# A change to a kernel

A Trainium2 kernel in Tile for eight cores. Each change is traced through the code before it is run; then its result is given, and at the end why.

## The inputs

From the reference program:

~~~python
kernel_name = 'mk_cond_seq_d2_seqx_r4_95e627'
~~~

The reference program's inputs, by name, type and shape, before any split over the cores:

~~~text
x: bfloat16 [4, 512, 288]
cond_1152: bfloat16 [4, 288]
L0_cond_w_adaln: bfloat16 [288, 1728]
L0_cond_b_adaln: bfloat16 [1728]
L0_cond_w_qkv: bfloat16 [288, 864]
L0_cond_b_qkv: bfloat16 [864]
L0_cond_w_proj: bfloat16 [288, 288]
L0_cond_b_proj: bfloat16 [288]
L0_cond_w_gate: bfloat16 [288, 4]
L0_cond_w1: bfloat16 [4, 288, 1152]
L0_cond_b1: bfloat16 [4, 1152]
L0_cond_w2: bfloat16 [4, 1152, 288]
L0_cond_b2: bfloat16 [4, 288]
L1_cond_P: bfloat16 [288, 64]
L1_cond_W: bfloat16 [2016, 288]
L1_cond_b: bfloat16 [2016]
~~~

## The kernel

This version passes the check below.

~~~python
import concourse.bass as bass
import concourse.tile as tile
from concourse import mybir
F32 = mybir.dt.float32
BF = mybir.dt.bfloat16
U32 = mybir.dt.uint32
I32 = mybir.dt.int32
ALU = mybir.AluOpType
ACTF = mybir.ActivationFunctionType
AX = mybir.AxisListType
C = 288
NH = 16
HD = 18
NE = 4
HID = 1152
NCHOL = (6, 4)
NSIGN = (14, 6)
WARM1 = 12
CUT = 6
NSQ = 5
def input_shard_spec():
    return {
        "x": (("core_a", "core_b"), None, None),
        "cond_1152": (("core_a", "core_b"), None),
    }
def kernel(tc, ins, outs):
    nc = tc.nc
    pid = nc.partition_id()
    half = pid % 2
    x = ins["x"]
    cond = ins["cond_1152"]
    w_ad, b_ad = ins["L0_cond_w_adaln"], ins["L0_cond_b_adaln"]
    w_qkv, b_qkv = ins["L0_cond_w_qkv"], ins["L0_cond_b_qkv"]
    w_proj, b_proj = ins["L0_cond_w_proj"], ins["L0_cond_b_proj"]
    w_gate = ins["L0_cond_w_gate"]
    w1, b1, w2, b2 = ins["L0_cond_w1"], ins["L0_cond_b1"], ins["L0_cond_w2"], ins["L0_cond_b2"]
    P, W, bW = ins["L1_cond_P"], ins["L1_cond_W"], ins["L1_cond_b"]
    out = outs[0]
    V, A, G, T, SY = nc.vector, nc.scalar, nc.gpsimd, nc.tensor, nc.sync
    from contextlib import ExitStack
    with ExitStack() as st:
        cp = st.enter_context(tc.sbuf_pool(name="const", bufs=1))
        wk = st.enter_context(tc.sbuf_pool(name="work", bufs=2))
        ptp = st.enter_context(tc.sbuf_pool(name="pt", bufs=6))
        hp = st.enter_context(tc.sbuf_pool(name="hmid", bufs=2))
        psS = st.enter_context(tc.psum_pool(name="psS", bufs=2))
        psA = st.enter_context(tc.psum_pool(name="psA", bufs=1))
        psO = st.enter_context(tc.psum_pool(name="psO", bufs=1))
        psQ = st.enter_context(tc.psum_pool(name="psQ", bufs=1))
        psE = st.enter_context(tc.psum_pool(name="psE", bufs=1))
        dp = st.enter_context(tc.tile_pool(name="dram", bufs=1, space=bass.MemoryType.DRAM))
        def S_tile(shape, dt, name):
            return psS.tile(shape, dt, name=name, tag="S")
        def A_tile(shape, dt, name):
            return psA.tile(shape, dt, name=name, tag="A")
        _cache = {}
        def one(shape, dt=F32, name=None):
            if name not in _cache:
                _cache[name] = cp.tile(shape, dt, name=name)
            return _cache[name]
        def O_tile(shape, dt, name):
            return psO.tile(shape, dt, name=name, tag="O")
        def E_tile(shape, dt, name):
            return psE.tile(shape, dt, name=name, tag="E")
        x_sb = one([128, 4, C], BF, "x_sb")
        xin = x[0, :, :]
        wad = one([97, 3, 6 * C], BF, "wad")
        wad_src = w_ad.rearrange("(c p) n -> p c n", p=96)
        c_col = one([96, 3], BF, "c_col")
        c_bc = one([128, C], BF, "c_bc")
        wq_sb = one([128, 2, 3 * C], BF, "wq_sb")
        wq3 = one([128, 2, 72], BF, "wq3")
        wv3 = one([32, C], BF, "wv3")
        brow = one([1, 3 * C], BF, "brow")
        p_sb = one([96, 3, 64], BF, "p_sb")
        wq_src = w_qkv[0:256, :].rearrange("(c p) n -> p c n", p=128)
        A.dma_start(out=x_sb[:, 0:2, :], in_=xin[bass.ds(half * 256, 256), :].rearrange("(t p) c -> p t c", p=128))
        A.dma_start(out=x_sb[:, 2:4, :], in_=xin[bass.ds((1 - half) * 256, 256), :].rearrange("(t p) c -> p t c", p=128))
        SY.dma_start(out=c_col[:], in_=cond.rearrange("o (c p) -> p (o c)", p=96), allow_slow_non_contiguous=True)
        SY.dma_start(out=p_sb[:], in_=P.rearrange("(c p) d -> p c d", p=96))
        SY.dma_start(out=wad[0:96, :, 0:576], in_=wad_src[:, :, 0:576])
        SY.dma_start(out=wad[96:97, 2, :], in_=b_ad[None, :])
        SY.dma_start(out=brow[:], in_=b_qkv[None, :])
        SY.dma_start(out=wq_sb[:, :, 0:576], in_=wq_src[:, :, 0:576])
        for j in range(4):
            SY.dma_start(out=wq3[32 * j:32 * j + 32, :, :],
                         in_=w_qkv[256:288, 0:576].rearrange("p (k n) -> p k n", k=2)[:, :, 72 * j:72 * j + 72])
        SY.dma_start(out=wq_sb[:, :, 576:864], in_=wq_src[:, :, 576:864])
        SY.dma_start(out=wv3[:], in_=w_qkv[256:288, 576:864])
        bv_bc = one([128, C], BF, "bv_bc")
        SY.dma_start(out=bv_bc[:], in_=b_qkv[None, 576:864].to_broadcast([128, C]))
        SY.dma_start(out=c_bc[:], in_=cond[0:1, :].to_broadcast([128, C]))
        w_sb = one([126, 16, C], BF, "w_sb")
        SY.dma_start(out=w_sb[:], in_=W.rearrange("(p c) k -> p c k", p=126))
        bW_sb = one([126, 16], BF, "bW_sb")
        SY.dma_start(out=bW_sb[:], in_=bW.rearrange("(p c) -> p c", p=126))
        SY.dma_start(out=wad[0:96, :, 576:], in_=wad_src[:, :, 576:])
        wp_sb = one([96, 3, C], BF, "wp_sb")
        SY.dma_start(out=wp_sb[:], in_=w_proj.rearrange("(g p) c -> p g c", p=96))
        bp_row = one([1, C], BF, "bp_row")
        SY.dma_start(out=bp_row[:], in_=b_proj[None, :])
        wg_sb = one([128, 3, NE], BF, "wg_sb")
        SY.dma_start(out=wg_sb[:, 0:2, :], in_=w_gate[0:256, :].rearrange("(c p) e -> p c e", p=128))
        SY.dma_start(out=wg_sb[0:32, 2, :], in_=w_gate[256:288, :])
        w1_sb = one([128, NE, 2, HID], BF, "w1_sb")
        w1c = one([128, NE, 3, 128], BF, "w1c")
        w2_sb = one([128, NE, 9, C], BF, "w2_sb")
        b1_row = one([36, 128], BF, "b1_row")
        SY.dma_start(out=b1_row[:], in_=b1.rearrange("e (t p) -> (e t) p", p=128))
        b2_sb = one([NE, C], BF, "b2_sb")
        SY.dma_start(out=b2_sb[:], in_=b2[:, :])
        w1c_src = w1[:, 256:288, :].rearrange("e p (t c) -> p e t c", c=128)
        for rg, ts in ((0, (0, 2)), (1, (1, 3)), (2, (4, 6)), (3, (5, 7))):
            for sl, t in enumerate(ts):
                SY.dma_start(out=w1c[32 * rg:32 * rg + 32, :, sl, :], in_=w1c_src[:, :, t, :])
        SY.dma_start(out=w1c[0:32, :, 2, :], in_=w1c_src[:, :, 8, :])
        def load_experts(es):
            for e in es:
                SY.dma_start(out=w1_sb[:, e], in_=w1[e, 0:256, :].rearrange("(c p) h -> p c h", p=128))
                SY.dma_start(out=w2_sb[:, e], in_=w2[e].rearrange("(t p) c -> p t c", p=128))
        load_experts((0, 1))
        idb = one([128, 128], BF, "idb")
        G.memset(idb[:], 0.0)
        G.affine_select(out=idb[:], in_=idb[:], compare_op=ALU.not_equal, fill=1.0, base=0, pattern=[[-1, 128]], channel_multiplier=1)
        ones = one([128, 128], BF, "ones")
        V.memset(ones[:], 1.0)
        onef = one([128, 1], F32, "onef")
        V.memset(onef[:], 1.0)
        mhalf = one([128, 4], F32, "mhalf")
        V.memset(mhalf[:], -0.5)
        econ = one([128, 2], F32, "econ")
        V.memset(econ[:], 2.718281828459045)
        ok = one([128, 4], F32, "ok")
        V.memset(ok[:], 1.0)
        wqk = one([128, 2, 2, NH, 32], BF, "wqk")
        wqk3 = one([128, 2, 4, 32], BF, "wqk3")
        V.memset(wqk[:], 0.0)
        V.memset(wqk3[:], 0.0)
        va = one([128, 4, NH, HD + 1], BF, "va")
        V.memset(va[:], 1.0)
        bpad = one([1, 2, NH, 32], BF, "bpad")
        G.memset(bpad[:], 0.0)
        G.memset(bpad[:, 1, :, HD:HD + 1], 1.0)
        scol = one([97, 3], BF, "scol")
        V.memset(scol[:], 1.0)
        td = one([1, 1], F32, "td")
        A.activation(td[:], onef[0:1, :], ACTF.Tanh)
        th = one([96, 3], F32, "th")
        A.activation(th[:], c_col[:], ACTF.Tanh, scale=0.5)
        t2 = one([96, 3], F32, "t2")
        def chain_setup():
            idf = one([64, 64], F32, "idf")
            G.memset(idf[:], 0.0)
            G.affine_select(out=idf[:], in_=idf[:], compare_op=ALU.not_equal, fill=1.0, base=0, pattern=[[-1, 64]], channel_multiplier=1)
            nmask = one([64, 2, 64], F32, "nmask")
            G.memset(nmask[:], 0.0)
            for i in range(2):
                G.affine_select(out=nmask[:, i, :], in_=nmask[:, i, :], compare_op=ALU.is_ge, fill=-1.0, base=0, pattern=[[-1, 64]], channel_multiplier=1)
            g_ps = psQ.tile([64, 64], F32, name="g_ps", tag="Q")
            for c in range(3):
                T.matmul(g_ps[:], lhsT=p_sb[:, c, :], rhs=p_sb[:, c, :], start=(c == 0), stop=(c == 2))
            GI = one([64, 128], F32, "GI")
            V.tensor_copy(out=GI[:, 0:64], in_=g_ps[:])
            V.tensor_copy(out=GI[:, 64:128], in_=idf[:])
            pt_ps = psQ.tile([64, C], BF, name="pt_ps", tag="Q")
            for c in range(3):
                T.transpose(pt_ps[:, c * 96:(c + 1) * 96], p_sb[:, c, :], idb[0:96, 0:96])
            GB = one([64, 128], BF, "GB")
            V.tensor_copy(out=GB[:, 0:64], in_=g_ps[:])
            V.tensor_copy(out=GB[:, 64:128], in_=idf[:])
            pT = one([64, C], F32, "pT")
            V.tensor_copy(out=pT[:], in_=pt_ps[:])
        chain_setup()
        KS = (96, 96, 97)
        def mod_cols(ps, col, v):
            for cc in range(2):
                for k in range(3):
                    T.matmul(ps[:, col + cc:col + cc + 1], lhsT=wad[0:KS[k], k, v * C + cc * 128: v * C + cc * 128 + 128],
                             rhs=scol[0:KS[k], k:k + 1], start=(k == 0), stop=(k == 2))
            for k in range(3):
                for j in range(4):
                    T.matmul(ps[32 * j:32 * j + 32, col + 2:col + 3], lhsT=wad[0:KS[k], k, v * C + 256: v * C + 288],
                             rhs=scol[0:KS[k], k:k + 1], start=(k == 0), stop=(k == 2), tile_position=(0, 32 * j))
        def stats(src, mv, ve, rstd, t0, n):
            for t in range(t0, t0 + n):
                bs = wk.tile([128, 6], F32, name="bs", tag="bs")
                V.bn_stats(out=bs[:], in_=src[:, t, :])
                V.bn_aggr(out=mv[:, t, :], in_=bs[:])
            V.tensor_scalar(out=ve[:, t0:t0 + n], in0=mv[:, t0:t0 + n, 1], scalar1=1e-6, scalar2=None, op0=ALU.add)
            G.tensor_tensor(out=rstd[:, t0:t0 + n], in0=ve[:, t0:t0 + n], in1=mhalf[:, 0:n], op=ALU.pow)
        def normalize(src, xh, mv, rstd, t):
            V.tensor_scalar(out=xh[:, t, 0:256], in0=src[:, t, 0:256], scalar1=mv[:, t, 0:1], scalar2=rstd[:, t:t + 1], op0=ALU.subtract, op1=ALU.mult)
            V.tensor_scalar(out=xh[:, t, 256:384].rearrange("p (r c) -> p r c", r=4),
                            in0=src[:, t, 256:288].unsqueeze(1).to_broadcast([128, 4, 32]),
                            scalar1=mv[:, t, 0:1], scalar2=rstd[:, t:t + 1], op0=ALU.subtract, op1=ALU.mult)
        def modulate(dst, c, ps, m, act):
            if act:
                A.activation(dst[:, c, :], ps, ACTF.Identity, scale=m[:, 3 + c:4 + c], bias=m[:, c:c + 1])
            else:
                V.tensor_scalar(out=dst[:, c, :], in0=ps, scalar1=m[:, 3 + c:4 + c], scalar2=m[:, c:c + 1], op0=ALU.mult, op1=ALU.add)
        xh1 = one([128, 4, 384], BF, "xh1")
        mv1 = one([128, 4, 2], F32, "mv1")
        ve1 = one([128, 4], F32, "ve1")
        rstd1 = one([128, 4], F32, "rstd1")
        m1 = one([128, 6], F32, "m1")
        bcol = one([128, 8], F32, "bcol")
        xmT = one([128, 3, 512], BF, "xmT")
        with tc.manual_schedule(engines={mybir.EngineType.DVE}):
            stats(x_sb, mv1, ve1, rstd1, 0, 2)
            stats(x_sb, mv1, ve1, rstd1, 2, 2)
            V.scalar_tensor_tensor(out=t2[:], in0=th[:], scalar=1.0, in1=c_col[:], op0=ALU.add, op1=ALU.mult)
            V.tensor_scalar(out=scol[0:96, :], in0=t2[:], scalar1=0.5, scalar2=None, op0=ALU.mult)
            normalize(x_sb, xh1, mv1, rstd1, 0)
            normalize(x_sb, xh1, mv1, rstd1, 1)
            m1_ps = A_tile([128, 6], F32, "m1_ps")
            mod_cols(m1_ps, 0, 0)
            mod_cols(m1_ps, 3, 1)
            V.tensor_copy(out=bpad[:, :, :, 0:HD], in_=brow[:, 0:576].rearrange("p (k h d) -> p k h d", k=2, d=HD))
            normalize(x_sb, xh1, mv1, rstd1, 2)
            V.tensor_copy(out=m1[:, 0:3], in_=m1_ps[:, 0:3])
            V.tensor_scalar(out=m1[:, 3:6], in0=m1_ps[:, 3:6], scalar1=1.0, scalar2=None, op0=ALU.add)
            normalize(x_sb, xh1, mv1, rstd1, 3)
            tp = S_tile([128, 4, 512], BF, "tp1")
            for t in range(4):
                for c in range(3):
                    T.transpose(tp[:, c, t * 128:(t + 1) * 128], xh1[:, t, c * 128:(c + 1) * 128], idb[:])
            bc_ps = A_tile([128, 8], F32, "bc_ps")
            for k in range(2):
                for g in range(4):
                    T.matmul(bc_ps[:, k * 4 + g:k * 4 + g + 1], lhsT=bpad[0:1, k, 4 * g:4 * g + 4, :].rearrange("p h d -> p (h d)"),
                             rhs=ones[0:1, 0:1], start=True, stop=True)
            V.tensor_copy(out=bcol[:], in_=bc_ps[:])
            V.tensor_copy(out=wqk3[:, :, :, 0:HD], in_=wq3[:].rearrange("p k (h d) -> p k h d", d=HD))
            for c in range(3):
                modulate(xmT, c, tp[:, c, :], m1, c == 1)
        for c in range(2):
            G.tensor_copy(out=wqk[:, c, :, :, 0:HD], in_=wq_sb[:, c, 0:576].rearrange("p (k h d) -> p k h d", k=2, d=HD))
        kT = one([128, 4, 512], BF, "kT")
        qT = one([128, 4, 256], BF, "qT")
        def qk_proj(pr, k, n, dst):
            ks = S_tile([128, 2, 512], F32, "ks")
            for b in range(2):
                g = 2 * pr + b
                for c in range(2):
                    T.matmul(ks[:, b, 0:n], lhsT=wqk[:, c, k, 4 * g:4 * g + 4, :].rearrange("p h d -> p (h d)"), rhs=xmT[:, c, 0:n], start=(c == 0), stop=False)
            for b in range(2):
                g = 2 * pr + b
                r = slice(32 * g, 32 * g + 32)
                T.matmul(ks[:, b, 0:n], lhsT=wqk3[r, k, :, :].rearrange("p h d -> p (h d)"), rhs=xmT[r, 2, 0:n], start=False, stop=True, tile_position=(32 * g, 0))
            for b in range(2):
                g = 2 * pr + b
                if b == 0 or pr == 1:
                    V.tensor_scalar(out=dst[:, g, :], in0=ks[:, b, 0:n], scalar1=bcol[:, 4 * k + g:4 * k + g + 1], scalar2=None, op0=ALU.add)
                else:
                    A.activation(dst[:, g, :], ks[:, b, 0:n], ACTF.Identity, bias=bcol[:, 4 * k + g:4 * k + g + 1])
        qk_proj(0, 1, 512, kT)
        qk_proj(0, 0, 256, qT)
        for t in range(4):
            vs = (A_tile if t % 2 else O_tile)([128, C], F32, "vs")
            for c in range(2):
                T.matmul(vs[:], lhsT=xmT[:, c, t * 128:(t + 1) * 128], rhs=wq_sb[:, c, 576:864], start=(c == 0), stop=False)
            T.matmul(vs[:], lhsT=xmT[0:32, 2, t * 128:(t + 1) * 128], rhs=wv3[:], start=False, stop=True)
            V.tensor_tensor(out=va[:, t, :, 0:HD], in0=vs[:].rearrange("p (h d) -> p h d", d=HD), in1=bv_bc[:].rearrange("p (h d) -> p h d", d=HD), op=ALU.add)
        qk_proj(1, 1, 512, kT)
        qk_proj(1, 0, 256, qT)
        SCALE = HD ** -0.5
        wpg = one([96, 3, C], BF, "wpg")
        bpg = one([1, C], BF, "bpg")
        def true_max():
            mxs = one([128, 2, NH], F32, "mxs")
            for t in range(2):
                for h in range(NH):
                    r = slice(32 * (h % 4), 32 * (h % 4) + 32)
                    sq = S_tile([128, 512], F32, "sq")
                    T.matmul(sq[:], lhsT=qT[r, h // 4, t * 128:(t + 1) * 128], rhs=kT[r, h // 4, :], start=True, stop=True, tile_position=(32 * (h % 4), 0))
                    V.tensor_reduce(out=mxs[:, t, h:h + 1], in_=sq[:], axis=AX.X, op=ALU.max)
            nm = one([128, 2, NH], BF, "nm")
            V.tensor_scalar(out=nm[:], in0=mxs[:], scalar1=-1.0, scalar2=None, op0=ALU.mult)
            nmT = one([NH, 256], BF, "nmT")
            np_ = A_tile([NH, 256], BF, "nm_ps")
            for t in range(2):
                T.transpose(np_[:, t * 128:(t + 1) * 128], nm[:, t, :], idb[:])
            V.tensor_copy(out=nmT[:], in_=np_[:])
            for h in range(NH):
                p0 = 32 * (h % 4) + HD
                SY.dma_start(out=qT[p0:p0 + 1, h // 4, :], in_=nmT[h:h + 1, :])
        x2 = [one([128, 1, C], F32, "x2_%d" % t) for t in range(2)]
        def att_steps(robust):
            ops = [None, None]
            steps = [(t, g, hh) for t in range(2) for g in range(4) for hh in range(2)]
            pts = {}
            def scores(i):
                t, g, hh = steps[i]
                sp = S_tile([128, 2, 512], F32, "sp")
                for kc in range(4):
                    for b in range(2):
                        j = 2 * hh + b
                        r = slice(32 * j, 32 * j + 32)
                        T.matmul(sp[:, b, kc * 128:(kc + 1) * 128], lhsT=kT[r, g, kc * 128:(kc + 1) * 128], rhs=qT[r, g, t * 128:t * 128 + 128], start=True, stop=True, tile_position=(32 * j, 0))
                pt = ptp.tile([128, 2, 512], BF, name="pt", tag="pt")
                A.activation(pt[:], sp[:], ACTF.Exp, scale=SCALE)
                pts[i] = pt
            def weigh(i):
                t, g, hh = steps[i]
                if i % 8 == 0:
                    ops[t] = O_tile([128, NH, HD + 1], F32, "op%d" % t)
                for b in range(2):
                    h = 4 * g + 2 * hh + b
                    for kc in range(4):
                        T.matmul(ops[t][:, h, :], lhsT=pts[i][:, b, kc * 128:kc * 128 + 128], rhs=va[:, kc, h, :],
                                 start=(i % 8 == 0 and b == 0 and kc == 0), stop=(i % 8 == 7 and b == 1 and kc == 3))
            scores(0)
            scores(1)
            for i in range(16):
                if i + 2 < 16:
                    scores(i + 2)
                weigh(i)
                if i == 7:
                    post(ops[0], 0, robust)
            if not robust:
                gd = one([1, 1], BF, "gd")
                A.activation(gd[:], pts[15][0:1, 0, 0:1], ACTF.Gelu_apprx_tanh)
            post(ops[1], 1, robust)
        def post(op, t, robust):
            rl = wk.tile([128, NH], F32, name="rl", tag="rl")
            V.reciprocal(out=rl[:], in_=op[:, :, HD])
            ob = wk.tile([128, C], BF, name="ob", tag="ob")
            V.tensor_tensor(out=ob[:].rearrange("p (h d) -> p h d", d=HD), in0=op[:, :, 0:HD], in1=rl[:].unsqueeze(2).to_broadcast([128, NH, HD]), op=ALU.mult)
            if not robust:
                l = one([128, 2, NH], F32, "l")
                V.tensor_copy(out=l[:, t, :], in_=op[:, :, HD])
            ot_ps = A_tile([96, 3, 128], BF, "ot_ps")
            for c in range(3):
                T.transpose(ot_ps[:, c, :], ob[:, c * 96:(c + 1) * 96], idb[:])
            oT = wk.tile([96, 3, 128], BF, name="oT", tag="oT")
            V.tensor_copy(out=oT[:], in_=ot_ps[:])
            yp = A_tile([128, C], F32, "yp")
            for c in range(3):
                T.matmul(yp[:], lhsT=oT[:, c, :], rhs=wpg[:, c, :], start=(c == 0), stop=False)
            T.matmul(yp[:], lhsT=ones[0:1, 0:128], rhs=bpg[:], start=False, stop=True)
            V.tensor_tensor(out=x2[t][:, 0, :], in0=yp[:], in1=x_sb[:, t, :], op=ALU.add)
            ln2(t)
            gates(t)
        def softmax_ok():
            l = one([128, 2, NH], F32, "l")
            lo = one([128, 2, NH], F32, "lo")
            V.tensor_scalar(out=lo[:], in0=l[:], scalar1=1e-30, scalar2=None, op0=ALU.is_gt)
            V.scalar_tensor_tensor(out=lo[:], in0=l[:], scalar=1e30, in1=lo[:], op0=ALU.is_lt, op1=ALU.mult)
            ls = one([128, 1], F32, "ls")
            V.tensor_reduce(out=ls[:], in_=lo[:], axis=AX.XY, op=ALU.add)
            V.tensor_scalar(out=ok[:, 0:1], in0=ls[:], scalar1=2.0 * NH - 0.5, scalar2=None, op0=ALU.is_gt)
        def mod_row(v, name):
            ps = E_tile([128, C], F32, name + "_ps")
            for k in range(3):
                T.matmul(ps[:], lhsT=scol[0:KS[k], k:k + 1].to_broadcast([KS[k], 128]), rhs=wad[0:KS[k], k, v * C:(v + 1) * C], start=(k == 0), stop=(k == 2))
            t = one([128, C], F32, name)
            V.tensor_copy(out=t[:], in_=ps[:])
            return t
        def prep():
            gm = mod_row(2, "gm")
            G.tensor_tensor(out=wpg[:], in0=wp_sb[:], in1=gm[0:96, :].unsqueeze(1).to_broadcast([96, 3, C]), op=ALU.mult)
            G.tensor_tensor(out=bpg[:], in0=bp_row[:], in1=gm[0:1, :], op=ALU.mult)
            m2_ps = E_tile([128, 6], F32, "m2_ps")
            mod_cols(m2_ps, 0, 3)
            mod_cols(m2_ps, 3, 4)
            m2 = one([128, 6], F32, "m2")
            V.tensor_copy(out=m2[:, 0:3], in_=m2_ps[:, 0:3])
            V.tensor_scalar(out=m2[:, 3:6], in0=m2_ps[:, 3:6], scalar1=1.0, scalar2=None, op0=ALU.add)
            gl = mod_row(5, "gl")
            b1_ps = E_tile([128, 36], BF, "b1_ps")
            T.transpose(b1_ps[:], b1_row[:], idb[0:36, 0:36])
            b1f = one([128, 36], F32, "b1f")
            V.tensor_copy(out=b1f[:], in_=b1_ps[:])
            return m2, gl, b1f
        xnT = [one([128, 3, 128], BF, "xnT%d" % t) for t in range(2)]
        cw = [one([128, NE], F32, "cw%d" % t) for t in range(2)]
        acc = [one([128, C], F32, "acc%d" % t) for t in range(2)]
        def ln2(t):
            xh2 = wk.tile([128, 1, 384], BF, name="xh2", tag="xh2")
            mv2 = wk.tile([128, 1, 2], F32, name="mv2", tag="mv2")
            ve2 = wk.tile([128, 1], F32, name="ve2", tag="ve2")
            rstd2 = wk.tile([128, 1], F32, name="rstd2", tag="rstd2")
            stats(x2[t], mv2, ve2, rstd2, 0, 1)
            normalize(x2[t], xh2, mv2, rstd2, 0)
            tp = A_tile([128, 3, 128], BF, "tp2")
            for c in range(3):
                T.transpose(tp[:, c, :], xh2[:, 0, c * 128:(c + 1) * 128], idb[:])
            for c in range(3):
                modulate(xnT[t], c, tp[:, c, :], m2, t == 1 and c == 1)
        def gates(t):
            def w(shape, name, dt=F32):
                return wk.tile(shape, dt, name=name, tag=name)
            def b4(ap):
                return ap.to_broadcast([128, NE])
            lg_ps = A_tile([128, NE], F32, "lg_ps")
            for c in range(2):
                T.matmul(lg_ps[:], lhsT=xnT[t][:, c, :], rhs=wg_sb[:, c, :], start=(c == 0), stop=False)
            T.matmul(lg_ps[:], lhsT=xnT[t][0:32, 2, :], rhs=wg_sb[0:32, 2, :], start=False, stop=True)
            lg = w([128, NE], "lg")
            V.tensor_copy(out=lg[:], in_=lg_ps[:])
            mx = w([128, 2], "mx")
            eq = w([128, 2, NE], "eq")
            lg2 = w([128, NE], "lg2")
            V.tensor_reduce(out=mx[:, 0:1], in_=lg[:], axis=AX.X, op=ALU.max)
            V.tensor_tensor(out=eq[:, 0], in0=lg[:], in1=b4(mx[:, 0:1]), op=ALU.is_equal)
            V.scalar_tensor_tensor(out=lg2[:], in0=eq[:, 0], scalar=-1e30, in1=lg[:], op0=ALU.mult, op1=ALU.add)
            V.tensor_reduce(out=mx[:, 1:2], in_=lg2[:], axis=AX.X, op=ALU.max)
            V.tensor_tensor(out=eq[:, 1], in0=lg2[:], in1=b4(mx[:, 1:2]), op=ALU.is_equal)
            dd = w([128, 1], "dd")
            V.tensor_tensor(out=dd[:], in0=mx[:, 1:2], in1=mx[:, 0:1], op=ALU.subtract)
            ed = w([128, 1], "ed")
            G.tensor_tensor(out=ed[:], in0=econ[:, 0:1], in1=dd[:], op=ALU.pow)
            gg = w([128, 2], "gg")
            den = w([128, 1], "den")
            V.tensor_scalar(out=den[:], in0=ed[:], scalar1=1.0, scalar2=None, op0=ALU.add)
            V.reciprocal(out=gg[:, 0:1], in_=den[:])
            V.tensor_tensor(out=gg[:, 1:2], in0=ed[:], in1=gg[:, 0:1], op=ALU.mult)
            cwa = w([128, NE], "cwa")
            V.tensor_scalar(out=cwa[:], in0=eq[:, 0], scalar1=gg[:, 0:1], scalar2=None, op0=ALU.mult)
            V.scalar_tensor_tensor(out=cw[t][:], in0=eq[:, 1], scalar=gg[:, 1:2], in1=cwa[:], op0=ALU.mult, op1=ALU.add)
            cwh = w([128, NE], "cwh", BF)
            V.tensor_copy(out=cwh[:], in_=cw[t][:])
            ct_ps = A_tile([NE, 128], BF, "ct_ps")
            T.transpose(ct_ps[:], cwh[:], idb[:])
            cwT = w([NE, 128], "cwT", BF)
            V.tensor_copy(out=cwT[:], in_=ct_ps[:])
            b2p = A_tile([128, C], F32, "b2p")
            T.matmul(b2p[:], lhsT=cwT[:], rhs=b2_sb[:], start=True, stop=True)
            V.tensor_copy(out=acc[t][:], in_=b2p[:])
        RG = {0: (0, 0), 2: (0, 1), 1: (1, 0), 3: (1, 1), 4: (2, 0), 6: (2, 1), 5: (3, 0), 7: (3, 1), 8: (0, 2)}
        x3 = [one([128, C], F32, "x3_%d" % t) for t in range(2)]
        yb = [one([128, C], F32, "yb%d" % t) for t in range(2)]
        def expert(e, t):
            hT = hp.tile([128, 9, 128], BF, name="hT", tag="hT")
            for t0, n in ((0, 4), (4, 4), (8, 1)):
                hs = S_tile([128, 2, 512], F32, "hs")
                def o(i):
                    return hs[:, i % 2, (i // 2) * 128:(i // 2) * 128 + 128]
                for i in range(n):
                    for c in range(2):
                        T.matmul(o(i), lhsT=w1_sb[:, e, c, (t0 + i) * 128:(t0 + i + 1) * 128], rhs=xnT[t][:, c, :], start=(c == 0 and i < 2), stop=False)
                for i in range(n):
                    rg, sl = RG[t0 + i]
                    r = slice(32 * rg, 32 * rg + 32)
                    T.matmul(o(i), lhsT=w1c[r, e, sl, :], rhs=xnT[t][r, 2, :], start=False, stop=(i >= 2 or n == 1), tile_position=(32 * rg, 0))
                for i in range(n):
                    f = e * 9 + t0 + i
                    A.activation(hT[:, t0 + i, :], o(i), ACTF.Gelu_apprx_tanh, bias=b1f[:, f:f + 1])
            eo = (O_tile if e % 2 else A_tile)([128, C], F32, "eo")
            for k in range(9):
                T.matmul(eo[:], lhsT=hT[:, k, :], rhs=w2_sb[:, e, k, :], start=(k == 0), stop=(k == 8))
            if e < NE - 1:
                V.scalar_tensor_tensor(out=acc[t][:], in0=eo[:], scalar=cw[t][:, e:e + 1], in1=acc[t][:], op0=ALU.mult, op1=ALU.add)
            else:
                tmp = wk.tile([128, C], F32, name="tmp", tag="tmp")
                V.scalar_tensor_tensor(out=tmp[:], in0=eo[:], scalar=cw[t][:, e:e + 1], in1=gl[:], op0=ALU.mult, op1=ALU.mult)
                V.tensor_tensor(out=x3[t][:], in0=tmp[:], in1=yb[t][:], op=ALU.add)
            if e == NE - 2:
                t1_ = wk.tile([128, C], F32, name="t1_", tag="t1_")
                V.tensor_tensor(out=t1_[:], in0=acc[t][:], in1=gl[:], op=ALU.mult)
                V.tensor_tensor(out=yb[t][:], in0=t1_[:], in1=x2[t][:, 0, :], op=ALU.add)
        def skew():
            tb = one([128, C], F32, "tb")
            A.activation(tb[:], c_bc[:], ACTF.Tanh, scale=0.5)
            tb2 = one([128, C], F32, "tb2")
            V.scalar_tensor_tensor(out=tb2[:], in0=tb[:], scalar=1.0, in1=c_bc[:], op0=ALU.add, op1=ALU.mult)
            sbc = one([128, C], F32, "sbc")
            V.tensor_scalar(out=sbc[:], in0=tb2[:], scalar1=0.5, scalar2=None, op0=ALU.mult)
            prod = one([126, 4, C], F32, "prod")
            v_sb = one([126, 16], F32, "v_sb")
            for c in range(16):
                G.tensor_tensor(out=prod[:, c % 4, :], in0=w_sb[:, c, :], in1=sbc[0:126, :], op=ALU.mult)
                V.tensor_reduce(out=v_sb[:, c:c + 1], in_=prod[:, c % 4, :], axis=AX.X, op=ALU.add)
            vb = one([126, 16], F32, "vb")
            V.tensor_tensor(out=vb[:], in0=v_sb[:], in1=bW_sb[:], op=ALU.add)
            vd = dp.tile([2112, 1], F32, name="vd")
            zt = one([1, 96], F32, "zt")
            G.memset(zt[:], 0.0)
            SY.dma_start(out=vd[0:1, :].rearrange("a b -> b a"), in_=zt[:, 0:1])
            SY.dma_start(out=vd[2017:2112, :].rearrange("a b -> b a"), in_=zt[:, 0:95])
            SY.dma_start(out=vd[1:2017, :].rearrange("(p c) o -> p (c o)", p=126), in_=vb[:])
            load_experts((2, 3))
            ii = one([64, 1], F32, "ii")
            G.iota(ii[:], pattern=[[0, 1]], base=0, channel_multiplier=1, allow_small_or_imprecise_dtypes=True)
            i2 = one([64, 1], F32, "i2")
            G.tensor_scalar(out=i2[:], in0=ii[:], scalar1=-0.5, scalar2=62.5, op0=ALU.mult, op1=ALU.add)
            i3 = one([64, 1], F32, "i3")
            G.tensor_tensor(out=i3[:], in0=i2[:], in1=ii[:], op=ALU.mult)
            idx = one([64, 1], U32, "idx")
            G.tensor_copy(out=idx[:], in_=i3[:])
            au = one([64, 64], F32, "au")
            G.indirect_dma_start(out=au[:], out_offset=None, in_=vd[:], in_offset=bass.IndirectOffsetOnAxis(ap=idx[:, 0:1], axis=0))
        T2 = one([96, 3, C], BF, "T2")
        VS = one([64, C], BF, "VS")
        def small(a, b, col, tol, shape):
            d = wk.tile(shape, F32, name="sd", tag="sd%d" % col)
            if b is not None:
                V.tensor_tensor(out=d[:], in0=a, in1=b, op=ALU.subtract)
                a = d[:]
            d2 = wk.tile(shape, F32, name="sd2", tag="se%d" % col)
            r = wk.tile([64, 1], F32, name="sr", tag="sr")
            V.tensor_tensor_reduce(out=d2[:], in0=a, in1=a, scale=1.0, scalar=0.0, op0=ALU.mult, op1=ALU.add, accum_out=r[:])
            V.tensor_scalar(out=ok[0:64, col:col + 1], in0=r[:], scalar1=tol, scalar2=None, op0=ALU.is_lt)
        def basis(robust):
            nchol, nsign = ((0, 64), (0, 64)) if robust else (NCHOL, NSIGN)
            GI, GB, pT, idf, nmask = (one(None, None, n) for n in ("GI", "GB", "pT", "idf", "nmask"))
            junk = one([64, 64], F32, "junk")
            dinv = one([64, 1], F32, "dinv")
            def diag_of(K):
                q = wk.tile([64, 1], F32, name="q", tag="q")
                V.tensor_tensor_reduce(out=junk[:], in0=K, in1=idf[:], scale=1.0, scalar=0.0, op0=ALU.mult, op1=ALU.add, accum_out=q[:])
                return q
            q = diag_of(GI[:, 0:64])
            V.reciprocal(out=dinv[:], in_=q[:])
            KX = GI if robust else GB
            for it in range(sum(nchol)):
                low = it < nchol[0]
                dt = BF if low else F32
                nN = wk.tile([64, 64], dt, name="nN", tag="nN%d" % low)
                V.scalar_tensor_tensor(out=nN[:], in0=KX[:, 0:64], scalar=dinv[:, 0:1], in1=nmask[:, 0, :], op0=ALU.mult, op1=ALU.mult)
                z = psQ.tile([64, 128], F32, name="z", tag="Q")
                T.matmul(z[:], lhsT=nN[:], rhs=KX[:], start=True, stop=True)
                if it > 0:
                    q = diag_of(KX[:, 0:64])
                    V.reciprocal(out=dinv[:], in_=q[:])
                low = it + 1 < nchol[0]
                KXn = wk.tile([64, 128], BF if low else F32, name="KX", tag="KX%d" % low)
                V.tensor_tensor(out=KXn[:], in0=z[:], in1=GI[:], op=ALU.add)
                KXo, KX = KX, KXn
            if not robust:
                small(KX[:, 64:128], KXo[:, 64:128], 1, 1e-6, [64, 64])
            q = diag_of(KX[:, 0:64])
            rs = one([64, 1], F32, "rs")
            G.tensor_tensor(out=rs[:], in0=q[:], in1=mhalf[0:64, 0:1], op=ALU.pow)
            WT = one([64, 64], F32, "WT")
            V.tensor_scalar(out=WT[:], in0=KX[:, 64:128], scalar1=rs[:, 0:1], scalar2=None, op0=ALU.mult)
            w_ps = psQ.tile([64, 64], F32, name="w_ps", tag="Q")
            T.transpose(w_ps[:], WT[:], idf[:])
            Wm = one([64, 64], F32, "Wm")
            V.tensor_copy(out=Wm[:], in_=w_ps[:])
            q1_ps = psQ.tile([64, 2, 64], F32, name="q1_ps", tag="Q")
            T.matmul(q1_ps[:, 0, :], lhsT=pT[:, 0:64], rhs=Wm[:], start=True, stop=True)
            T.matmul(q1_ps[:, 1, :], lhsT=Wm[:], rhs=pT[:, 0:64], start=True, stop=True)
            QQ = one([64, 2, 64], F32, "QQ")
            V.tensor_copy(out=QQ[:], in_=q1_ps[:])
            v0_ps = psQ.tile([64, C], F32, name="v0_ps", tag="Q")
            T.matmul(v0_ps[:], lhsT=Wm[:], rhs=pT[:], start=True, stop=True)
            V0 = one([64, C], F32, "V0")
            V.tensor_copy(out=V0[:], in_=v0_ps[:])
            def sign_d(K):
                q = diag_of(K)
                sg = wk.tile([64, 1], F32, name="sg", tag="sg")
                V.tensor_scalar(out=sg[:], in0=q[:], scalar1=0.0, scalar2=2.0, op0=ALU.is_ge, op1=ALU.mult)
                D = wk.tile([64, 1], F32, name="D", tag="D")
                V.scalar_tensor_tensor(out=D[:], in0=sg[:], scalar=-1.0, in1=q[:], op0=ALU.add, op1=ALU.add)
                V.reciprocal(out=dinv[:], in_=D[:])
                return sg
            K2 = QQ
            if not robust:
                K2 = one([64, 2, 64], BF, "QB")
                V.tensor_copy(out=K2[:], in_=QQ[:])
            sign_d(QQ[:, 0, :])
            for it in range(sum(nsign)):
                low = it < nsign[0]
                lt = wk.tile([64, 2, 64], BF if low else F32, name="lt", tag="lt%d" % low)
                V.scalar_tensor_tensor(out=lt[:], in0=K2[:], scalar=dinv[:, 0:1], in1=nmask[:], op0=ALU.mult, op1=ALU.mult)
                z = psQ.tile([64, 2, 64], F32, name="z2", tag="Q")
                T.matmul(z[:, 0, :], lhsT=lt[:, 1, :], rhs=K2[:, 0, :], start=True, stop=True)
                T.matmul(z[:, 1, :], lhsT=lt[:, 0, :], rhs=K2[:, 1, :], start=True, stop=True)
                if it > 0:
                    sign_d(K2[:, 0, :])
                low = it + 1 < nsign[0]
                K2n = wk.tile([64, 2, 64], BF if low else F32, name="K2", tag="K2%d" % low)
                V.tensor_tensor(out=K2n[:], in0=z[:], in1=QQ[:], op=ALU.add)
                K2o, K2 = K2, K2n
            if not robust:
                small(K2[:], K2o[:], 2, 1e-6, [64, 2, 64])
            sg = sign_d(K2[:, 0, :])
            sS = one([64, 1], F32, "sS")
            V.tensor_scalar(out=sS[:], in0=sg[:], scalar1=-1.0, scalar2=1.0, op0=ALU.mult, op1=ALU.add)
            V.tensor_scalar(out=VS[:], in0=V0[:], scalar1=sS[:, 0:1], scalar2=None, op0=ALU.mult)
        def rotation(robust):
            nsq = 14 if robust else NSQ
            idf, nmask, au = (one(None, None, n) for n in ("idf", "nmask", "au"))
            aus = one([64, 64], F32, "aus")
            V.scalar_tensor_tensor(out=aus[:], in0=au[:], scalar=-(2.0 ** -nsq), in1=nmask[:, 0, :], op0=ALU.mult, op1=ALU.mult)
            at_ps = E_tile([64, 64], F32, "at_ps")
            T.transpose(at_ps[:], aus[:], idf[:])
            X = one([64, 64], F32, "X")
            nX = one([64, 64], F32, "nX")
            V.scalar_tensor_tensor(out=X[:], in0=at_ps[:], scalar=-1.0, in1=aus[:], op0=ALU.mult, op1=ALU.add)
            V.scalar_tensor_tensor(out=nX[:], in0=aus[:], scalar=-1.0, in1=at_ps[:], op0=ALU.mult, op1=ALU.add)
            def mm_e(l, r, name, n=64):
                ps = E_tile([64, n], F32, name)
                T.matmul(ps[:], lhsT=l, rhs=r, start=True, stop=True)
                return ps
            X2 = one([64, 64], F32, "X2")
            V.tensor_copy(out=X2[:], in_=mm_e(nX[:], X[:], "x2p")[:])
            if not robust:
                small(X2[:], None, 3, 1.0 / 64, [64, 64])
            x3p = mm_e(nX[:], X2[:], "x3p")
            X3 = one([64, 64], F32, "X3")
            nX3 = one([64, 64], F32, "nX3")
            V.tensor_scalar(out=nX3[:], in0=x3p[:], scalar1=-1.0, scalar2=None, op0=ALU.mult)
            V.tensor_copy(out=X3[:], in_=x3p[:])
            def poly(name, coefs):
                p_ = one([64, 64], F32, name)
                V.tensor_scalar(out=p_[:], in0=coefs[0][1], scalar1=coefs[0][0], scalar2=None, op0=ALU.mult)
                for cf, m in coefs[1:]:
                    V.scalar_tensor_tensor(out=p_[:], in0=m, scalar=cf, in1=p_[:], op0=ALU.mult, op1=ALU.add)
                return p_
            B2 = poly("B2", [(1 / 720, idf[:]), (1 / 5040, X[:]), (1 / 40320, X2[:]), (1 / 362880, X3[:])])
            B1 = poly("B1", [(1 / 6, idf[:]), (1 / 24, X[:]), (1 / 120, X2[:])])
            B0 = poly("B0", [(1.0, idf[:]), (1.0, X[:]), (0.5, X2[:])])
            C1 = one([64, 64], F32, "C1")
            V.tensor_tensor(out=C1[:], in0=mm_e(nX3[:], B2[:], "t1p")[:], in1=B1[:], op=ALU.add)
            RR = wk.tile([64, 2, 64], F32, name="RR", tag="RR")
            V.tensor_tensor(out=RR[:, 0, :], in0=mm_e(nX3[:], C1[:], "t2p")[:], in1=B0[:], op=ALU.add)
            rt_ps = E_tile([64, 64], F32, "rt_ps")
            T.transpose(rt_ps[:], RR[:, 0, :], idf[:])
            V.tensor_copy(out=RR[:, 1, :], in_=rt_ps[:])
            for it in range(nsq):
                rp = E_tile([64, 2, 64], F32, "rp")
                T.matmul(rp[:, 0, :], lhsT=RR[:, 1, :], rhs=RR[:, 0, :], start=True, stop=True)
                T.matmul(rp[:, 1, :], lhsT=RR[:, 0, :], rhs=RR[:, 1, :], start=True, stop=True)
                if it < nsq - 1:
                    RR = wk.tile([64, 2, 64], F32, name="RR", tag="RR")
                    V.tensor_copy(out=RR[:], in_=rp[:])
            RTI = one([64, 64], BF, "RTI")
            V.tensor_tensor(out=RTI[:], in0=rp[:, 1, :], in1=idf[:], op=ALU.subtract)
        def combine():
            RTI = one(None, None, "RTI")
            y_ps = E_tile([64, C], F32, "y_ps")
            T.matmul(y_ps[:], lhsT=RTI[:], rhs=VS[:], start=True, stop=True)
            y_sb = one([64, C], BF, "y_sb")
            V.tensor_copy(out=y_sb[:], in_=y_ps[:])
            for c in range(3):
                t2_ps = E_tile([96, C], F32, "t2_ps")
                T.matmul(t2_ps[:], lhsT=VS[:, c * 96:(c + 1) * 96], rhs=y_sb[:], start=True, stop=True)
                V.tensor_copy(out=T2[:, c, :], in_=t2_ps[:])
        fin = [one([128, C], BF, "fin%d" % t) for t in range(2)]
        every = [one([128, 8, C], BF, "every%d" % t) for t in range(2)]
        dst = out.rearrange("b (h t p) c -> p (b h) t c", h=2, t=2)
        def tail(t):
            x3b = wk.tile([128, C], BF, name="x3b", tag="x3b")
            V.tensor_copy(out=x3b[:], in_=x3[t][:])
            tp = S_tile([96, 3, 128], BF, "tp3")
            for c in range(3):
                T.transpose(tp[:, c, :], x3b[:, c * 96:(c + 1) * 96], idb[:])
            xT = wk.tile([96, 3, 128], BF, name="xT", tag="xT")
            V.tensor_copy(out=xT[:], in_=tp[:])
            fp = A_tile([128, C], F32, "fp")
            for c in range(3):
                T.matmul(fp[:], lhsT=xT[:, c, :], rhs=T2[:, c, :], start=(c == 0), stop=(c == 2))
            V.tensor_tensor(out=fin[t][:], in0=fp[:], in1=x3[t][:], op=ALU.add)
        def gather(t):
            with tc.collective(replica_groups=[list(range(8))], shared_outs=[every[t][:]], sems=1) as cc:
                (recv,) = cc.sems
                cc.remote_dma_broadcast_einops(every[t][:], fin[t][:], remote_sem=recv, repeat="R p f -> S p R f")
                cc.wait_inc(recv, 16, acquire=[every[t][:]])
            SY.dma_start(out=dst[:, :, t, :], in_=every[t][:])
        def main(robust):
            if robust:
                true_max()
            basis(robust)
            if not robust:
                skew()
            att_steps(robust)
            rotation(robust)
            combine()
            for e, t in ORDER[:CUT]:
                expert(e, t)
        ORDER = [(e, t) for t in range(2) for e in range(NE)]
        m2, gl, b1f = prep()
        main(False)
        softmax_ok()
        ok_ps = psQ.tile([1, 4], F32, name="ok_ps", tag="Q")
        T.matmul(ok_ps[:], lhsT=onef[:], rhs=ok[:], start=True, stop=True)
        okn = one([1, 1], F32, "okn")
        V.tensor_reduce(out=okn[:], in_=ok_ps[:], axis=AX.X, op=ALU.add)
        bad = one([1, 1], I32, "bad")
        V.tensor_scalar(out=bad[:], in0=okn[:], scalar1=511.5, scalar2=None, op0=ALU.is_lt)
        rv = nc.values_load(bad[0:1, 0:1], min_val=0, max_val=1)
        with tc.If(rv > 0):
            main(True)
        tail(0)
        gather(0)
        for e, t in ORDER[CUT:]:
            expert(e, t)
        tail(1)
        gather(1)
~~~

## The check

Each version is built for the chip and then run in the instruction-level simulator with its race detector on. The run must end, and the outputs must be finite and agree with the reference within bounds. A version can fail by a data race, a semaphore race, a deadlock, NaN or inf, wrong values, a read of memory that it has not written, or a refusal by the build. The simulator fills memory that was never written with NaN and refuses most reads of bytes that still belong to an earlier tile. Tile gives a tile its slot at its first write; tiles of one tag take their slots in the order in which the code first writes them, while other ready work may be reordered; a deadlock over slots is found when the kernel is built.

## Change 1, to the kernel above

~~~diff
--- before.py
+++ after.py
@@ -18,6 +18,210 @@
 WARM1 = 12
 CUT = 6
 NSQ = 5
+class _Op:
+    __slots__ = ("eng", "call", "kind", "cost", "deps", "succ", "prio", "done", "start", "idx", "cols", "dma", "order", "nm")
+class Planner:
+    ENG = {"PE": 0, "ACT": 1, "DVE": 2, "POOL": 3, "SP": 4}
+    def __init__(self, nc):
+        self.ops = []
+        self.live = True
+        self.acc = {}
+        self.tags = {}
+        self.known = {}
+        self.first = {}
+        self.real = {"PE": nc.tensor, "ACT": nc.scalar, "DVE": nc.vector, "POOL": nc.gpsimd, "SP": nc.sync}
+    def proxy(self, eng):
+        planner = self
+        class Proxy:
+            def __getattr__(self, m):
+                fn = getattr(planner.real[eng], m)
+                def call(*a, **kw):
+                    if not planner.live:
+                        return fn(*a, **kw)
+                    planner.add(eng, fn, m, a, kw)
+                return call
+        return Proxy()
+    @staticmethod
+    def region(ap):
+        t = ap.tensor
+        pat = ap.ap
+        if "DRAM" in str(ap.space).upper() or not isinstance(ap.offset, int):
+            return (t.name, 0, 1 << 30, 0, 1 << 30)
+        pstr = pat[0][0]
+        if pstr == 0:
+            return (t.name, 0, 1 << 30, 0, 1 << 30)
+        p0, f0 = ap.offset // pstr, ap.offset % pstr
+        hi = f0 + sum(s * (n - 1) for s, n in pat[1:] if s > 0) + 1
+        return (t.name, p0, p0 + pat[0][1], f0, hi)
+    def add(self, eng, fn, m, a, kw):
+        op = _Op()
+        op.eng, op.call, op.kind, op.idx = eng, (fn, a, kw), m, len(self.ops)
+        op.deps, op.succ, op.done, op.start, op.prio = {}, [], None, None, 0.0
+        outs = [kw[k] for k in ("out", "accum_out") if k in kw and kw[k] is not None]
+        rest = list(a)
+        if "out" not in kw:
+            outs.append(rest.pop(0))
+        ins = [v for v in rest + [v for k, v in kw.items() if k not in ("out", "accum_out")] if hasattr(v, "tensor") and hasattr(v, "offset")]
+        if "in_offset" in kw:
+            ins.append(kw["in_offset"].ap)
+        op.nm = getattr(outs[0].tensor, "source_name", None) or outs[0].tensor.name
+        self.cost(op, outs, ins, kw)
+        for ap in outs + ins:
+            self.slot(op, ap)
+        for ap in ins:
+            self.touch(op, ap, False)
+        for ap in outs:
+            self.touch(op, ap, True)
+        self.ops.append(op)
+    def slot(self, op, ap):
+        t = ap.tensor
+        tag = getattr(t, "tag", None)
+        if tag is None:
+            return
+        if t.name in self.known:
+            if self.first[t.name] is not op:
+                op.deps.setdefault(self.first[t.name], -1.0)
+            return
+        self.known[t.name] = tag
+        bufs = t.tag_meta.bufs or 1
+        hist = self.tags.setdefault(tag, [])
+        if len(hist) >= bufs:
+            for o, w, r in self.acc.get(hist[-bufs], []):
+                self.dep(op, o, "war")
+        if hist:
+            op.deps.setdefault(self.first[hist[-1]], 0.0)
+        hist.append(t.name)
+        self.first[t.name] = op
+    def dep(self, op, o, kind):
+        if o is op:
+            return
+        if o.dma:
+            lat = 0.0
+        elif o.eng == op.eng and (o.eng == "PE" or kind != "raw"):
+            lat = 0.0
+        elif o.eng == op.eng:
+            lat = 120.0
+        else:
+            lat = {"PE": 230.0, "DVE": 130.0, "ACT": 140.0, "POOL": 130.0, "SP": 100.0}[o.eng]
+        key = lat if not (lat == 0.0 and o.eng == op.eng and kind != "raw" and not o.dma) else -1.0
+        if op.deps.get(o, -2.0) < key:
+            op.deps[o] = key
+    def touch(self, op, ap, write):
+        name, p0, p1, f0, f1 = reg = self.region(ap)
+        psum = "PSUM" in str(ap.space).upper()
+        hist = self.acc.setdefault(name, [])
+        for o, w, r in hist:
+            if not (write or w):
+                continue
+            same = psum and write and w and o.eng == "PE" and op.eng == "PE"
+            if same or (r[1] < p1 and p0 < r[2] and r[3] < f1 and f0 < r[4]):
+                self.dep(op, o, "raw" if (w and not write) else "war")
+        if write:
+            hist[:] = [h for h in hist if not (h[2][1] >= p0 and h[2][2] <= p1 and h[2][3] >= f0 and h[2][4] <= f1) or h[0].eng == "PE" or psum]
+        hist.append((op, write, reg))
+    def cost(self, op, outs, ins, kw):
+        def n(ap):
+            k = 1
+            for s in ap.shape[1:]:
+                k *= s
+            return k
+        N = max([n(outs[0])] + [n(i) for i in ins if op.eng != "PE"])
+        op.dma, op.cols = 0.0, 0.0
+        if "dma_start" in op.kind:
+            op.dma = outs[0].nbytes() / 335.0
+            op.cost = {"SP": 379.0, "ACT": 60.0, "POOL": 900.0}[op.eng]
+        elif op.eng == "PE":
+            f32 = "float32" in str(ins[0].dtype)
+            rows = ins[0].shape[0]
+            cols = n(outs[0])
+            op.cols = cols * (4 if f32 else 1) * (0.5 if kw.get("tile_position", (0, 0)) != (0, 0) or rows <= 32 else 1.0)
+            op.cost = None
+        elif op.eng == "ACT":
+            op.cost = 55.0 + N * 0.833
+        elif op.eng == "DVE":
+            two = op.kind in ("scalar_tensor_tensor",)
+            op.cost = 70.0 + N * (1.3 if two else 1.04)
+            if op.kind == "memset":
+                op.cost = 30.0 + N * 0.26
+        else:
+            op.cost = 60.0 + N * (1.0 if op.kind in ("tensor_copy", "memset") else 1.9)
+            if kw.get("op") is not None and "pow" in str(kw.get("op")):
+                op.cost = 560.0 + 50.0 * N
+    def plan(self, warm_at=None, hold=110.0):
+        ops = self.ops
+        for op in ops:
+            for d in op.deps:
+                d.succ.append(op)
+        for op in reversed(ops):
+            c = op.cost if op.cost is not None else max(30.0, op.cols / 1.6)
+            tail = 0.0
+            for s in op.succ:
+                l = max(0.0, s.deps[op])
+                tail = max(tail, s.prio + l + (2000.0 + op.dma if op.dma else 0.0))
+            op.prio = tail + c
+        wait = {op: len(op.deps) for op in ops}
+        ready = {e: [] for e in self.ENG}
+        for op in ops:
+            if not wait[op]:
+                ready[op.eng].append(op)
+        free = {e: 0.0 for e in self.ENG}
+        fifo = 0.0
+        tick_len = 8192 / 2.4
+        tick, counted, warm, seq = 0, 0.0, False, []
+        rdy = {}
+        def ready_at(op):
+            if op not in rdy:
+                rdy[op] = max([max(0.0, l) + d.done for d, l in op.deps.items()] + [0.0])
+            return rdy[op]
+        left = len(ops)
+        while left:
+            best = None
+            for e, cand in ready.items():
+                if cand:
+                    t = max(free[e], min(ready_at(o) for o in cand))
+                    if best is None or t < best[0]:
+                        best = (t, e)
+            t, e = best
+            cand = [o for o in ready[e] if ready_at(o) <= t + (0.0 if e == "SP" else hold)]
+            now = [o for o in cand if ready_at(o) <= t]
+            op = max(cand, key=lambda o: (o.prio, -o.idx))
+            if op not in now:
+                alt = max(now, key=lambda o: (o.prio, -o.idx))
+                dur = alt.cost if alt.cost is not None else max(30.0, alt.cols / 1.6)
+                if t + dur <= ready_at(op) or op.prio - alt.prio < 200.0:
+                    op = alt
+            ready[e].remove(op)
+            start = max(t, ready_at(op))
+            cost = op.cost
+            if cost is None:
+                k = int(start // tick_len)
+                if k != tick:
+                    warm = counted >= 3060 and k == tick + 1
+                    tick, counted = k, 0.0
+                cost = max(24.0 if op.cols > 1 else 22.0, op.cols / (1.95 if warm else 1.2))
+                counted += op.cols
+            op.start = start
+            free[e] = start + cost
+            if op.dma:
+                s = max(start + 1100.0, fifo)
+                fifo = s + op.dma
+                op.done = fifo + 950.0
+            else:
+                op.done = start + cost
+            seq.append(op)
+            left -= 1
+            for s in op.succ:
+                wait[s] -= 1
+                if not wait[s]:
+                    ready[s.eng].append(s)
+        self.ops, self.acc, self.tags, self.known = [], {}, {}, {}
+        seq.sort(key=lambda o: o.start)
+        self.seq = seq
+        return seq
+    def issue(self):
+        for op in self.plan():
+            fn, a, kw = op.call
+            fn(*a, **kw)
 def input_shard_spec():
     return {
         "x": (("core_a", "core_b"), None, None),
@@ -36,7 +240,8 @@
     w1, b1, w2, b2 = ins["L0_cond_w1"], ins["L0_cond_b1"], ins["L0_cond_w2"], ins["L0_cond_b2"]
     P, W, bW = ins["L1_cond_P"], ins["L1_cond_W"], ins["L1_cond_b"]
     out = outs[0]
-    V, A, G, T, SY = nc.vector, nc.scalar, nc.gpsimd, nc.tensor, nc.sync
+    pl = Planner(nc)
+    V, A, G, T, SY = (pl.proxy(e) for e in ("DVE", "ACT", "POOL", "PE", "SP"))
     from contextlib import ExitStack
     with ExitStack() as st:
         cp = st.enter_context(tc.sbuf_pool(name="const", bufs=1))
@@ -205,7 +410,7 @@
         m1 = one([128, 6], F32, "m1")
         bcol = one([128, 8], F32, "bcol")
         xmT = one([128, 3, 512], BF, "xmT")
-        with tc.manual_schedule(engines={mybir.EngineType.DVE}):
+        if True:
             stats(x_sb, mv1, ve1, rstd1, 0, 2)
             stats(x_sb, mv1, ve1, rstd1, 2, 2)
             V.scalar_tensor_tensor(out=t2[:], in0=th[:], scalar=1.0, in1=c_col[:], op0=ALU.add, op1=ALU.mult)
@@ -436,13 +641,15 @@
                 hs = S_tile([128, 2, 512], F32, "hs")
                 def o(i):
                     return hs[:, i % 2, (i // 2) * 128:(i // 2) * 128 + 128]
-                for i in range(n):
-                    for c in range(2):
-                        T.matmul(o(i), lhsT=w1_sb[:, e, c, (t0 + i) * 128:(t0 + i + 1) * 128], rhs=xnT[t][:, c, :], start=(c == 0 and i < 2), stop=False)
-                for i in range(n):
-                    rg, sl = RG[t0 + i]
-                    r = slice(32 * rg, 32 * rg + 32)
-                    T.matmul(o(i), lhsT=w1c[r, e, sl, :], rhs=xnT[t][r, 2, :], start=False, stop=(i >= 2 or n == 1), tile_position=(32 * rg, 0))
+                for i0 in range(0, n, 2):
+                    pair = range(i0, min(n, i0 + 2))
+                    for i in pair:
+                        for c in range(2):
+                            T.matmul(o(i), lhsT=w1_sb[:, e, c, (t0 + i) * 128:(t0 + i + 1) * 128], rhs=xnT[t][:, c, :], start=(c == 0), stop=False)
+                    for i in pair:
+                        rg, sl = RG[t0 + i]
+                        r = slice(32 * rg, 32 * rg + 32)
+                        T.matmul(o(i), lhsT=w1c[r, e, sl, :], rhs=xnT[t][r, 2, :], start=False, stop=True, tile_position=(32 * rg, 0))
                 for i in range(n):
                     f = e * 9 + t0 + i
                     A.activation(hT[:, t0 + i, :], o(i), ACTF.Gelu_apprx_tanh, bias=b1f[:, f:f + 1])
@@ -680,6 +887,9 @@
         V.tensor_reduce(out=okn[:], in_=ok_ps[:], axis=AX.X, op=ALU.add)
         bad = one([1, 1], I32, "bad")
         V.tensor_scalar(out=bad[:], in0=okn[:], scalar1=511.5, scalar2=None, op0=ALU.is_lt)
+        with tc.manual_schedule():
+            pl.issue()
+        pl.live = False
         rv = nc.values_load(bad[0:1, 0:1], min_val=0, max_val=1)
         with tc.If(rv > 0):
             main(True)
~~~

### Trace

1. Hunks in the diff's order.
- New `_Op` and `Planner`: record each call as an op with dependencies, then sort and replay. They touch no buffer until `issue()`.
- `V, A, G, T, SY` become proxies of `pl`.
- `with tc.manual_schedule(engines={...DVE})` becomes `if True:`.
- `expert`: the `hs` matmuls go two output blocks at a time, with new `start` and `stop` flags. Tag "S", two banks per tile.
- Before `values_load`: `with tc.manual_schedule(): pl.issue()`, then `pl.live = False`.

2. Are all calls recorded properly? `add` takes `out` and `accum_out` by keyword, otherwise pops the first positional. `A.activation(td[:], onef[0:1, :], ACTF.Tanh)` gives out td and in onef. `T.transpose(tp, xh, idb)` gives two inputs. `T.matmul(ps, lhsT=, rhs=)` takes both from kw. `bias=`, `scale=`, `scalar1=` and `scalar=` are inputs when they carry `tensor` and `offset`. `indirect_dma_start` adds `in_offset.ap`. `memset` has no input, and `N` falls back to `n(outs[0])`. `V.tensor_tensor_reduce` records both outputs. No call escapes. The attributes `tag`, `tag_meta.bufs`, `source_name` and `nbytes()` belong to the builder; their definitions are not printed.

3. Can `region` miss an overlap? For SBUF and PSUM it takes `p0, f0` from the offset and an upper bound from the positive steps. `wad[96:97, 2, :]` gives p 96..97, f 2*1728..3*1728. The `mod_cols` read `wad[0:97, 2, ...]` covers p 0..97 and meets both that write and the `wad[0:96]` loads. Zero steps are skipped, so `unsqueeze(...).to_broadcast` reads stay at their element. The strided `va[:, t, :, 0:HD]` gets its bounding interval, which is conservative. DRAM, and register offsets such as `half * 256`, become the whole tensor. The three writes of `vd` are chained and the gather follows them. No miss is found.

4. Does pruning lose an edge? A covering SBUF write drops older entries only after `dep` has linked it to them, so order passes through it. PSUM and PE entries are all kept. In `basis`, `dinv` is read by `nN`, then rewritten by `V.reciprocal`; the read is in the list and a "war" edge arises. Data order holds, and Tile derives the semaphores again from the replayed calls.

5. Accumulation order on PE. `same = psum and write and w and o.eng == "PE" and op.eng == "PE"` links every pair of PE writes to one tile whatever the regions. In `weigh`, only the first matmul of 128 into `op0` has `start`, so it stays first. In `mod_cols`, columns finish one after another. Matmuls of other tiles may come between, but two live tiles do not share a bank.

6. `expert` by hand, t0=0, n=4. Pair (0,1): o(0) bank 0 columns 0..127, with c=0 start and c=1 adding; o(1) likewise in bank 1; then the 32-row matmuls add with `tile_position` 0 and 32. Pair (2,3): o(2) is bank 0 columns 128..255 with start=True. Does that start damage o(0)? The Trainium skill's PSUM page says a first matmul clears the bits of the bank, not the data, and warns only where the earlier group is still open. o(0) got its last add before, and step 5 holds that order. Before pair 2 nothing remains to be added to o(0). The last trip t0=8, n=1 has pair (0), RG (0,2), one group. Row tiles: 0 and 1 go to different banks, and in t0=4 rg 2 uses bank 0 for i=0,2 while rg 3 uses bank 1. No two different 32-row tiles share a bank here.

7. Is the replayed order a topological one? An op is ready only when `wait` reaches 0, and starts no earlier than `max(0, l) + d.done`. Costs are positive, so start times strictly follow dependencies, and sorting by start preserves them. Every engine's fixed order is then consistent with every recorded edge, which leaves no cycle among them.

8. Slots. `slot` makes a first write wait for the accesses of the tile `bufs` back, as recorded so far, and for the previous tile's first write. Which tile is accessed after its successor's first write is recorded? S: `sp` is read by Exp inside `scores`; `hs` by the Gelus; `ks` in place. pt with 6: tile i+2 replaces i-4, already weighed. O: `op1` starts at weigh(8), after `post(ops[0], ...)` at i==7. E: `x3p` has both reads before `t1p`; the last `rp` is read by RTI before `y_ps`. RR and K2 with 2: the old tile is read before the next but one. Q: `g_ps` is the exception.

9. `chain_setup`: `GI[:, 0:64]` copies `g_ps`; then `pt_ps` (tag Q, one slot) is written by three transposes; only then `V.tensor_copy(out=GB[:, 0:64], in_=g_ps[:])`. The planner's first transpose waits for the GI copy but has no edge to the GB copy. Can the replay put the transpose first, and does that hang? Tile releases `g_ps` after all its accessors, so such a transpose would wait for the GB copy on DVE. A cycle needs a DVE op, placed before GB, that depends on PE work placed behind that transpose.

10. Numbers for it. GI and GB become ready together, 230 after the matmuls. GI has the larger priority through `diag_of` and `reciprocal`. When GI ends at time x, the transpose is ready at x+130 (DVE "war"), while DVE is free at x. `diag_of` is ready at x+120, outside `hold=110`. GB feeds `nN` of the first of ten Cholesky trips followed by twenty sign trips, so its priority is among the highest and it most likely starts at x. Should a `bn_stats` take x, the transpose may precede GB, yet PE merely waits while DVE goes on to GB. The x path must pause for the POOL `pow` before any normalise, and such a gap admits GB. A cycle would require DVE to stay full of higher-priority work through a PE round trip. Not closed by an edge, but remote.

11. After the replay: `pl.live = False` precedes `main(True)`, `tail`, `gather` and the last `expert` calls, which go straight to the engines. `bad` is written in the replay before `values_load`. The planner removes no tile and no sync: removing the DVE manual block matters little because the whole replay is under `manual_schedule()`.

12. Weighing. Data order, accumulation flags and nearly all slot orders close. The riskiest access is the late GB read of `g_ps` against `pt_ps`; it rests on GB's priority rather than on an edge, and failure there would be a deadlock at build. The next risk is a builder attribute that is not printed. The riskiest flag change, the second start in a bank of `hs`, closes by the `same =` line. The forecast is a pass.

Verdict before the run: it passes the check (chance of passing: 73 in 100).

### Result

The version passed the check.

## Why change 1 passed

A near version deadlocked:

~~~text
concourse.bass_interp.DeadlockException: Deadlock detected!
Tile hT_555 (needed by I-1626, InstActivation from kernel.py::219) is waiting for a slot of tag 'hT' (without tag= or offset=, a tile's tag is its name) of pool 'hmid' (bufs=2); all of that tag's slots are held by hT_544, hT_549.
If the tiles on a line above must be live at the same time, raise bufs= for their tag or give some of them another tag.
Core 0, ins I-1627, InstMatmult from kernel.py::219 deadlocked waiting for instruction I-1626, InstActivation from kernel.py::219 to complete in instruction I-1627
[cut]
~~~

From that version to this one:

~~~diff
--- before.py
+++ after.py
@@ -29,4 +29,5 @@
         self.tags = {}
         self.known = {}
+        self.first = {}
         self.real = {"PE": nc.tensor, "ACT": nc.scalar, "DVE": nc.vector, "POOL": nc.gpsimd, "SP": nc.sync}
     def proxy(self, eng):
@@ -76,5 +77,9 @@
         t = ap.tensor
         tag = getattr(t, "tag", None)
-        if tag is None or t.name in self.known:
+        if tag is None:
+            return
+        if t.name in self.known:
+            if self.first[t.name] is not op:
+                op.deps.setdefault(self.first[t.name], -1.0)
             return
         self.known[t.name] = tag
@@ -85,7 +90,7 @@
                 self.dep(op, o, "war")
         if hist:
-            first = self.acc[hist[-1]][0][0]
-            op.deps.setdefault(first, 0.0)
+            op.deps.setdefault(self.first[hist[-1]], 0.0)
         hist.append(t.name)
+        self.first[t.name] = op
     def dep(self, op, o, kind):
         if o is op:
@@ -124,5 +129,5 @@
         op.dma, op.cols = 0.0, 0.0
         if "dma_start" in op.kind:
-            op.dma = outs[0].nbytes() / 0.335
+            op.dma = outs[0].nbytes() / 335.0
             op.cost = {"SP": 379.0, "ACT": 60.0, "POOL": 900.0}[op.eng]
         elif op.eng == "PE":
~~~

The place most likely to break is a slot order in `Planner.slot`. An `hT` tile (`bufs=2`) receives nine Gelu writes to disjoint slices. `touch` links none of them to another, and only the first recorded write gets the `"war"` edges to the accesses of the tile two back. Yet Tile gives the slot at the first write in the replayed order.

The line that keeps this right is `op.deps.setdefault(self.first[t.name], -1.0)`: every later access follows the recorded first write, so the slot wait comes first in the replay too.

The near version returned as soon as `t.name in self.known`. Its remaining Gelus carried no slot edge, and most of them could be sorted ahead of the recorded first one. Its message fits: an `InstActivation`, I-1626, needs hT_555 while hT_544 and hT_549 hold both slots, and I-1627, an `InstMatmult`, waits for it. Likely the `eo` matmuls that would free a slot stood behind I-1627 on PE; the message does not name them.

The deciding rule, slot at first write, comes from the stated check; the edge comes from the code. The `self.first` table also replaces a lookup in the prunable `self.acc`. The change from `0.335` to `335.0` alters planned times, not edges; its effect alone is not run. In the kernel before the change there is no planner, and the code writes all nine Gelus of one `hT` tile before those of the next.

On a chip. No chip run of this version is shown, and a pass in the simulator leaves that open.

The trace in hindsight. The pass was reached without the deciding line. Step 8 describes `slot` as making "a first write wait" and never mentions the branch for later accesses; `hT` is not examined. The forecast rested on steps 4, 5 and 7, which hold but for one number in step 5, and on that incomplete step.

Step 5 is false in a number: "the first matmul of 128 into `op0`". Eight `weigh` calls, two `b`, four `kc` make 64; the `start` conclusion stands.

Step 2 rested on attributes whose definitions are not printed; the build accepted them. Step 10 guessed at priorities. Step 9's missing edge from the `GB` copy to `pt_ps` is real in the passing version, but this build found no deadlock.

To carry over. When a change replays recorded Tile calls in a new order, check that every access of a tile, not only the first recorded write, is ordered behind the write that waits for the slot, above all where a tile is filled by disjoint writes.
